# A change to a kernel

A Trainium2 kernel in Tile for eight cores. Each change is traced through the code before it is run; then its result is given, and at the end why.

## The inputs

From the reference program:

~~~python
kernel_name = 'mk_flamingo_gated_d1_seqx_r8_f49a71'
~~~

The reference program's inputs, by name, type and shape, before any split over the cores:

~~~text
x: bfloat16 [32, 64, 128]
ctx_1024: bfloat16 [32, 64, 128]
g_xattn: bfloat16 [1]
g_ffn: bfloat16 [1]
L0_xattn_wq: bfloat16 [128, 128]
L0_xattn_bq: bfloat16 [128]
L0_xattn_wk: bfloat16 [128, 128]
L0_xattn_bk: bfloat16 [128]
L0_xattn_wv: bfloat16 [128, 128]
L0_xattn_bv: bfloat16 [128]
L0_xattn_wo: bfloat16 [128, 128]
L0_xattn_bo: bfloat16 [128]
L0_ffn_Wr: bfloat16 [128, 8]
L0_ffn_br: bfloat16 [8]
L0_ffn_Wg: bfloat16 [8, 128, 512]
L0_ffn_Wu: bfloat16 [8, 128, 512]
L0_ffn_Wd: bfloat16 [8, 512, 128]
~~~

## The kernel

This version passes the check below.

~~~python
from concourse import mybir
BF = mybir.dt.bfloat16
F32 = mybir.dt.float32
ALU = mybir.AluOpType
ACT = mybir.ActivationFunctionType
AX = mybir.AxisListType
ET = mybir.EngineType
E_ = 8
D = 128
H = 512
SCALE = 8 ** -0.5
NEG = -3.0e38
def input_shard_spec():
    mesh = ("core_a", "core_b", "hbm")
    return {"x": (mesh, None, None), "ctx_1024": (mesh, None, None)}
def kernel(tc, ins, outs):
    nc = tc.nc
    out = outs[0]
    V, S, G, T, SP = nc.vector, nc.scalar, nc.gpsimd, nc.tensor, nc.sync
    with tc.sbuf_pool(name="c", bufs=1) as cp, tc.sbuf_pool(name="h", bufs=3) as hp_, tc.psum_pool(
        name="big", bufs=5
    ) as pb, tc.psum_pool(name="pm", bufs=3) as pm, tc.manual_schedule(
        engines={ET.PE, ET.Activation, ET.DVE, ET.Pool}
    ):
        x_sb = cp.tile([128, 2, D], BF, name="x_sb")
        c_sb = cp.tile([128, 2, D], BF, name="c_sb")
        wq = cp.tile([128, D], BF, name="wq")
        wk = cp.tile([128, D], BF, name="wk")
        wv = cp.tile([128, D], BF, name="wv")
        wo = cp.tile([128, D], BF, name="wo")
        bqk = cp.tile([128, 2], BF, name="bqk")
        rows = cp.tile([128, 2, D], BF, name="rows")
        bc = cp.tile([128, 10], BF, name="bc")
        wr_sb = cp.tile([128, E_], BF, name="wr_sb")
        wg = cp.tile([128, E_, H], BF, name="wg")
        wu = cp.tile([128, E_, H], BF, name="wu")
        wd = cp.tile([128, E_, 4, D], BF, name="wd")
        S.preload_act_table_set("natural_log_exp_and_others")
        G.memset(rows[:], 0.0)
        SP.dma_start(out=x_sb[:], in_=ins["x"].rearrange("(t s) q d -> (s q) t d", t=2))
        SP.dma_start(out=c_sb[:], in_=ins["ctx_1024"].rearrange("(t s) q d -> (s q) t d", t=2))
        SP.dma_start(out=wk[:], in_=ins["L0_xattn_wk"][:, :])
        SP.dma_start(out=wq[:], in_=ins["L0_xattn_wq"][:, :])
        SP.dma_start(out=bqk[:, 1:2], in_=ins["L0_xattn_bk"][:].unsqueeze(1))
        SP.dma_start(out=wv[:], in_=ins["L0_xattn_wv"][:, :])
        SP.dma_start(out=wo[:], in_=ins["L0_xattn_wo"][:, :])
        SP.dma_start(out=wr_sb[:], in_=ins["L0_ffn_Wr"][:, :])
        SP.dma_start(out=rows[0:1, 1, :], in_=ins["L0_xattn_bo"][:].unsqueeze(0))
        SP.dma_start(out=bc[:, 8:9], in_=ins["g_xattn"][:].unsqueeze(0).to_broadcast([128, 1]))
        SP.dma_start(out=bc[:, 9:10], in_=ins["g_ffn"][:].unsqueeze(0).to_broadcast([128, 1]))
        SP.dma_start(out=bc[:, 0:8], in_=ins["L0_ffn_br"][:].unsqueeze(0).to_broadcast([128, 8]))
        def load_w(which, e, n=2):
            s = slice(e, e + n)
            if which == "d":
                SP.dma_start(out=wd[:, s, :, :], in_=ins["L0_ffn_Wd"][s].rearrange("e (p c) d -> p e c d", c=4))
            else:
                dst, src = (wg, "L0_ffn_Wg") if which == "g" else (wu, "L0_ffn_Wu")
                SP.dma_start(out=dst[:, s, :], in_=ins[src][s].rearrange("e d h -> d e h"))
        for w in (("g", 0), ("g", 2), ("u", 0), ("g", 4, 4), ("u", 2), ("d", 0), ("u", 4), ("d", 2), ("u", 6), ("d", 4, 4)):
            load_w(*w)
        ident = cp.tile([128, 128], BF, name="ident")
        identf = cp.tile([128, 128], F32, name="identf")
        maskn = cp.tile([128, 64], BF, name="maskn")
        maskt = cp.tile([128, 64], BF, name="maskt")
        id64x = cp.tile([128, 64, 8], BF, name="id64x")
        kmask = cp.tile([128, 8], F32, name="kmask")
        kmx = cp.tile([128, 8, 64], BF, name="kmx")
        blk = cp.tile([128, 128], BF, name="blk")
        ones = cp.tile([128, 128], BF, name="ones")
        om = cp.tile([128, 128], BF, name="om")
        mhalf = cp.tile([128, 1], F32, name="mhalf")
        mone = cp.tile([128, 2], F32, name="mone")
        eps = cp.tile([128, 1], F32, name="eps")
        vx = cp.tile([128, 2, 16, 2, 9], BF, name="vx")
        V.memset(ident[:], 1.0)
        V.memset(maskn[:], 0.0)
        V.memset(maskt[:], 0.0)
        V.memset(mhalf[:], -0.5)
        V.memset(mone[:], -1.0)
        V.memset(eps[:], 1e-5)
        V.memset(blk[:], 0.0)
        V.memset(blk[0:64, 0:64], 1.0)
        V.memset(blk[64:128, 64:128], 1.0)
        V.memset(ones[:], 1.0)
        V.memset(om[:], 1.0 / 128)
        G.affine_select(out=ident[:], in_=ident[:], pattern=[[-1, 128]], compare_op=ALU.is_equal, fill=0.0, base=0, channel_multiplier=1)
        for m, sg_ in ((maskn, 1), (maskt, -1)):
            for h in range(2):
                sl = slice(64 * h, 64 * h + 64)
                G.affine_select(out=m[sl, :], in_=m[sl, :], pattern=[[-sg_, 64]], compare_op=ALU.is_ge, fill=NEG, base=0, channel_multiplier=sg_)
        G.dma_start(out=bqk[:, 0:1], in_=ins["L0_xattn_bq"][:].unsqueeze(1))
        G.dma_start(out=rows[0:1, 0, :], in_=ins["L0_xattn_bv"][:].unsqueeze(0))
        G.memset(vx[:], 0.0)
        for s2 in range(2):
            G.memset(vx[64 * s2 : 64 * s2 + 64, :, :, s2, 8], 1.0)
        V.tensor_tensor(
            out=id64x[:], in0=ident[:, 0:64].unsqueeze(2).to_broadcast([128, 64, 8]),
            in1=ident[:, 64:128].unsqueeze(2).to_broadcast([128, 64, 8]), op=ALU.add,
        )
        V.tensor_reduce(out=kmask[:], in_=ident[:].rearrange("p (r h j) -> p h r j", r=2, j=8), axis=AX.XY, op=ALU.max)
        V.tensor_copy(out=kmx[:], in_=kmask[:].unsqueeze(2).to_broadcast([128, 8, 64]))
        tps = {}
        smat = {}
        stm = {}
        def score_bank(t, b):
            if (t, b) not in smat:
                smat[t, b] = pb.tile([128, 8, 64], F32, name=f"s{t}{b}", tag="big")
            T.matmul(out=smat[t, b][:], lhsT=ident[:], rhs=maskn[:].unsqueeze(1).to_broadcast([128, 8, 64]), start=True, stop=False, skip_group_check=True)
        def score_t_bank(t, b):
            z = pb.tile([128, 64, 8], F32, name=f"st{t}{b}", tag="big")
            T.matmul(out=z[:], lhsT=ident[:], rhs=maskt[:].unsqueeze(2).to_broadcast([128, 64, 8]), start=True, stop=False, skip_group_check=True)
            stm[t, b] = z
        xn = cp.tile([128, 2, D], BF, name="xn")
        st = cp.tile([128, 2, 6], F32, name="st")
        mv = cp.tile([128, 2, 2], F32, name="mv")
        rs = cp.tile([128, 2, 1], F32, name="rs")
        wT = cp.tile([128, 3, 128], BF, name="wT")
        woP = cp.tile([128, 2, 128], BF, name="woP")
        cT = cp.tile([128, 2, 128], BF, name="cT")
        xnT = cp.tile([128, 2, 128], BF, name="xnT")
        kb = cp.tile([128, 4, 64], BF, name="kb")
        kbig = cp.tile([128, 4, 8, 64], BF, name="kbig")
        qT = cp.tile([128, 2, 128], BF, name="qT")
        bqkf = cp.tile([128, 2], F32, name="bqkf")
        def ln_sum(t, src, st_, mv_, between=None):
            V.bn_stats(out=st_[:, t, :], in_=src)
            if between:
                between()
            V.bn_aggr(out=mv_[:, t, :], in_=st_[:, t, :])
        def rstd_act(t, mv_, rs_):
            S.activation(out=rs_[:, t, :], in_=mv_[:, t, 1:2], func=ACT.Ln, bias=eps[:])
            S.activation(out=rs_[:, t, :], in_=rs_[:, t, :], func=ACT.Exp, scale=-0.5)
        def rstd_pool(t, mv_, rs_, early=True):
            (V if early else G).tensor_scalar(out=rs_[:, t, :], in0=mv_[:, t, 1:2], scalar1=1e-5, scalar2=None, op0=ALU.add)
            G.tensor_tensor(out=rs_[:, t, :], in0=rs_[:, t, :], in1=mhalf[:], op=ALU.pow)
        def w_t(i, w):
            pw = pm.tile([128, 128], BF, name="pw", tag="m")
            T.transpose(out=pw[:], in_=w[:], identity=ident[:])
            if i == 1:
                V.tensor_copy(out=wT[:, i, :], in_=pw[:])
            else:
                S.copy(out=wT[:, i, :], in_=pw[:])
        def wo_t_pe():
            tps["wo"] = pw = pm.tile([128, 2, 128], BF, name="pw", tag="m")
            for h2 in range(2):
                for s2 in range(2):
                    T.transpose(out=pw[64 * s2 : 64 * s2 + 64, h2, :], in_=wo[:, 64 * h2 : 64 * h2 + 64], identity=ident[:])
        def wo_t_cp():
            S.copy(out=woP[:], in_=tps["wo"][:])
        def norm1(t):
            V.tensor_scalar(out=xn[:, t, :], in0=x_sb[:, t, :], scalar1=mv[:, t, 0:1], scalar2=rs[:, t, :], op0=ALU.subtract, op1=ALU.mult)
        def xn_trans(t):
            pxn = pm.tile([128, 128], BF, name="pxn", tag="m")
            T.transpose(out=pxn[:], in_=xn[:, t, :], identity=ident[:])
            if t == 0:
                V.tensor_copy(out=xnT[:, t, :], in_=pxn[:])
            else:
                S.copy(out=xnT[:, t, :], in_=pxn[:])
        def warm(n):
            pz = pb.tile([128, 512], F32, name="pz", tag="big")
            T.matmul(out=pz[:, 0:n], lhsT=ident[:], rhs=kmx[:].rearrange("p a b -> p (a b)")[:, 0:n], start=True, stop=True)
        def q_proj(t):
            pq = pm.tile([128, 128], F32, name="pq", tag="m")
            T.matmul(out=pq[:], lhsT=wT[:, 1, :], rhs=xnT[:, t, :], start=True, stop=True)
            S.activation(out=qT[:, t, :], in_=pq[:], func=ACT.Identity, bias=bqkf[:, 0:1], scale=SCALE)
        def k_bias(t):
            S.activation(out=kb[:, 2 * t : 2 * t + 2], in_=pk[:, 2 * t : 2 * t + 2], func=ACT.Identity, bias=bqkf[:, 1:2])
        def k_mask(eng, ss):
            n = ss.stop - ss.start
            eng.tensor_tensor(out=kbig[:, ss], in0=kb[:, ss].unsqueeze(2).to_broadcast([128, n, 8, 64]), in1=kmx[:].unsqueeze(1).to_broadcast([128, n, 8, 64]), op=ALU.mult)
        def scores(t, b):
            r = slice(64 * b, 64 * b + 64)
            for s2 in range(2):
                T.matmul(
                    out=smat[t, b][64 * s2 : 64 * s2 + 64], lhsT=qT[r, t, 64 * s2 : 64 * s2 + 64],
                    rhs=kbig[r, 2 * t + s2, :, :], start=False, stop=True, skip_group_check=True,
                )
        def scores_t(t, b, h0=0, h1=8):
            r = slice(64 * b, 64 * b + 64)
            for hs in range(h0, h1):
                for s2 in range(2):
                    T.matmul(
                        out=stm[t, b][64 * s2 : 64 * s2 + 64, :, hs], lhsT=kbig[r, 2 * t + s2, hs, :],
                        rhs=qT[r, t, 64 * s2 : 64 * s2 + 64], start=False, stop=False, skip_group_check=True,
                    )
        score_bank(0, 0)
        score_bank(0, 1)
        score_t_bank(0, 0)
        score_t_bank(0, 1)
        ln_sum(0, x_sb[:, 0, :], st, mv)
        rstd_act(0, mv, rs)
        ln_sum(1, x_sb[:, 1, :], st, mv)
        pc = pm.tile([128, 2, 128], BF, name="pc", tag="m")
        for t in range(2):
            T.transpose(out=pc[:, t, :], in_=c_sb[:, t, :], identity=ident[:])
        V.tensor_copy(out=cT[:], in_=pc[:])
        w_t(0, wk)
        norm1(0)
        score_bank(1, 0)
        pwq = pm.tile([128, 128], BF, name="pwq", tag="m")
        T.transpose(out=pwq[:], in_=wq[:], identity=ident[:])
        pk = pm.tile([128, 4, 64], F32, name="pk", tag="m")
        T.matmul(out=pk[:], lhsT=wT[:, 0, :], rhs=cT[:].rearrange("p a (b c) -> p (a b) c", c=64), start=True, stop=True)
        V.tensor_copy(out=bqkf[:, 1:2], in_=bqk[:, 1:2])
        V.tensor_copy(out=wT[:, 1, :], in_=pwq[:])
        V.tensor_copy(out=identf[:], in_=ident[:])
        xn_trans(0)
        k_bias(0)
        k_bias(1)
        score_bank(1, 0)
        G.tensor_scalar(out=bqkf[:, 0:1], in0=bqk[:, 0:1], scalar1=SCALE, scalar2=None, op0=ALU.mult)
        rstd_pool(1, mv, rs)
        k_mask(V, slice(0, 2))
        q_proj(0)
        k_mask(G, slice(3, 4))
        norm1(1)
        w_t(2, wv)
        wo_t_pe()
        wo_t_cp()
        scores(0, 0)
        scores(0, 1)
        k_mask(V, slice(2, 3))
        xn_trans(1)
        pv = pm.tile([128, 2, 128], F32, name="pv", tag="m")
        T.matmul(out=pv[:], lhsT=ones[:], rhs=rows[:, 0:1, :].to_broadcast([128, 2, 128]), start=True, stop=False, skip_group_check=True)
        for t in range(2):
            T.matmul(out=pv[:, t, :], lhsT=cT[:, t, :], rhs=wT[:, 2, :], start=False, stop=t == 1, skip_group_check=True)
        nmx = cp.tile([128, 2, 2, 8], BF, name="nmx")
        pT = {}
        dgs = {}
        def row_max(t, b):
            V.tensor_reduce(out=nmx[:, t, b, :], in_=smat[t, b][:], axis=AX.X, op=ALU.max, negate=True)
        def max_diag(t, b):
            dgs[t, b] = dg = hp_.tile([128, 64, 8], BF, name="dg")
            V.tensor_tensor(out=dg[:], in0=id64x[:], in1=nmx[:, t, b, :].unsqueeze(1).to_broadcast([128, 64, 8]), op=ALU.mult)
        def sub_max(t, b):
            T.matmul(out=stm[t, b][:], lhsT=blk[:], rhs=dgs[t, b][:], start=False, stop=True, skip_group_check=True)
            pT[t, b] = cp.tile([128, 8, 64], BF, name=f"p{t}{b}")
        def exps(t, b, h0=0, h1=8):
            S.activation(out=pT[t, b][:, h0:h1], in_=stm[t, b][:, :, h0:h1].rearrange("p a c -> p c a"), func=ACT.Exp)
        def sub_exp(t, b):
            sub_max(t, b)
            exps(t, b)
        pos = {}
        def attend(t, b):
            if b == 0:
                pos[t] = pm.tile([128, 8, 2, 9], F32, name="po", tag="m")
            for hs in range(8):
                T.matmul(out=pos[t][64 * b : 64 * b + 64, hs], lhsT=pT[t, b][:, hs, :], rhs=vx[:, t, 8 * b + hs], start=True, stop=True)
        x1 = cp.tile([128, 2, D], F32, name="x1")
        wrc = cp.tile([128, E_], F32, name="wrc")
        ri = cp.tile([128, 2, 8, 2, 1], F32, name="ri")
        on = cp.tile([128, 2, 128], BF, name="on")
        oT = cp.tile([128, 2, 128], BF, name="oT")
        st2 = cp.tile([128, 2, 6], F32, name="st2")
        mv2 = cp.tile([128, 2, 2], F32, name="mv2")
        rs2 = cp.tile([128, 2, 1], F32, name="rs2")
        xn2 = cp.tile([128, 2, D], BF, name="xn2")
        xn2T = cp.tile([128, 2, 128], BF, name="xn2T")
        x1T = cp.tile([128, 2, 128], F32, name="x1T")
        xsT = cp.tile([128, 2, 4, 128], BF, name="xsT")
        lg = cp.tile([128, 2, E_], F32, name="lg")
        m8 = cp.tile([128, 2, 8], F32, name="m8")
        ex = cp.tile([128, 2, E_], F32, name="ex")
        sm = cp.tile([128, 2, 1], F32, name="sm")
        gt = cp.tile([128, 2, E_], BF, name="gt")
        gtf = cp.tile([128, 2, 4], F32, name="gtf")
        def o_recip(t):
            V.reciprocal(out=ri[:, t], in_=pos[t][:, :, :, 8:9])
        def o_norm(t):
            V.tensor_tensor(
                out=on[:, t].rearrange("p (s h c) -> p h s c", s=2, c=8), in0=pos[t][:, :, :, 0:8],
                in1=ri[:, t].to_broadcast([128, 8, 2, 8]), op=ALU.mult,
            )
        def o_trans_pe(t):
            tps["o", t] = pot = pm.tile([128, 128], BF, name="pot", tag="m")
            T.transpose(out=pot[:], in_=on[:, t, :], identity=ident[:])
        def o_trans_cp(t):
            V.tensor_copy(out=oT[:, t, :], in_=tps["o", t][:])
        def o_trans(t):
            o_trans_pe(t)
            o_trans_cp(t)
        pas = {}
        def o_bias(t):
            pas[t] = pm.tile([128, 128], F32, name="pa", tag="m")
            T.matmul(out=pas[t][:], lhsT=ones[:], rhs=rows[:, 1, :], start=True, stop=False, skip_group_check=True)
        def o_proj(t):
            for h2 in range(2):
                for s2 in range(2):
                    r = slice(64 * s2, 64 * s2 + 64)
                    T.matmul(out=pas[t][r, :], lhsT=oT[r, t, 64 * h2 : 64 * h2 + 64], rhs=woP[r, h2, :], start=False, stop=h2 == 1, skip_group_check=True)
        def add_attn(t):
            pa = pas[t]
            V.scalar_tensor_tensor(out=x1[:, t, :], in0=pa[:], scalar=tg[:, 0:1], in1=x_sb[:, t, :], op0=ALU.mult, op1=ALU.add)
        def x1_trans_pe(t):
            tps["x", t] = px1 = pm.tile([128, 128], F32, name="px1", tag="m")
            T.transpose(out=px1[:], in_=x1[:, t, :], identity=identf[:])
        def x1_trans_cp(t):
            if t == 0:
                V.tensor_copy(out=x1T[:, t, :], in_=tps["x", t][:])
            else:
                S.copy(out=x1T[:, t, :], in_=tps["x", t][:])
        def x1_trans(t):
            x1_trans_pe(t)
            x1_trans_cp(t)
        def norm2(t):
            V.tensor_scalar(out=xn2[:, t, :], in0=x1[:, t, :], scalar1=mv2[:, t, 0:1], scalar2=rs2[:, t, :], op0=ALU.subtract, op1=ALU.mult)
        def xn2_trans_pe(t):
            tps["n", t] = pn2 = pm.tile([128, 128], BF, name="pn2", tag="m")
            T.transpose(out=pn2[:], in_=xn2[:, t, :], identity=ident[:])
        def xn2_trans_cp(t):
            if t == 0:
                V.tensor_copy(out=xn2T[:, t, :], in_=tps["n", t][:])
            else:
                S.copy(out=xn2T[:, t, :], in_=tps["n", t][:])
        def xn2_trans(t):
            xn2_trans_pe(t)
            xn2_trans_cp(t)
        prs = {}
        mk = cp.tile([128, 2, E_], F32, name="mk")
        def logits_bank(t):
            prs[t] = pm.tile([128, E_], F32, name="pr", tag="m")
        def logits(t):
            if t not in prs:
                logits_bank(t)
            T.matmul(out=prs[t][:], lhsT=x1T[:, t, :], rhs=wrc[:], start=True, stop=True)
        def route_l(t):
            V.scalar_tensor_tensor(out=lg[:, t, :], in0=prs[t][:], scalar=rs2[:, t, :], in1=bc[:, 0:8], op0=ALU.mult, op1=ALU.add)
        def route_m0(t):
            V.max(out=m8[:, t, :], in_=lg[:, t, :])
        def route_m1(t):
            (V if t == 0 else G).tensor_scalar(out=sm[:, t, :], in0=m8[:, t, 0:1], scalar1=m8[:, t, 1:2], scalar2=-0.5, op0=ALU.add, op1=ALU.mult)
            S.activation(out=ex[:, t, :], in_=lg[:, t, :], func=ACT.Tanh, bias=sm[:, t, :])
        def route_m2(t):
            (V if t == 0 else G).tensor_scalar(out=mk[:, t, :], in0=lg[:, t, :], scalar1=m8[:, t, 1:2], scalar2=tg[:, 2:3], op0=ALU.is_ge, op1=ALU.mult)
        def route_m(t):
            route_m0(t)
            route_m1(t)
            route_m2(t)
        def route_g(t):
            V.scalar_tensor_tensor(out=gt[:, t, :], in0=ex[:, t, :], scalar=1.0, in1=mk[:, t, :], op0=ALU.add, op1=ALU.mult)
            G.tensor_copy(out=gtf[:, t, :], in_=gt[:, t, 0:4])
        pgs = {}
        gbs = {}
        def gates_pe(t):
            pgs[t] = pg = pm.tile([128, 4, 128], F32, name="pg", tag="m")
            for e in range(4):
                T.matmul(out=pg[:, e, :], lhsT=gt[:, t, 4 + e : 5 + e].to_broadcast([128, 128]), rhs=ident[:], start=True, stop=True)
        def gates_copy(t):
            gbs[t] = gb = hp_.tile([128, 4, 128], BF, name="gb")
            S.copy(out=gb[:], in_=pgs[t][:])
        def gates_scale(t, i):
            xb = xn2T[:, t, :].unsqueeze(1).to_broadcast([128, 2, 128])
            G.tensor_tensor(out=xsT[:, t, i : i + 2, :], in0=gbs[t][:, i : i + 2], in1=xb, op=ALU.mult)
        sgs = {}
        hhs = {}
        pys = {}
        every = [cp.tile([32, 8, 4, D], BF, name=f"every{t}") for t in range(2)]
        mine = [cp.tile([128, D], BF, name=f"mine{t}") for t in range(2)]
        gs = {}
        def gate_mm(t, e):
            wge = wg[:, e, :].rearrange("p (m c) -> p c m", c=4)
            gs[t, e] = g = pb.tile([128, 4, 128], F32, name="g", tag="big")
            for c in range(4):
                T.matmul(out=g[:, c, :], lhsT=wge[:, c, :], rhs=xn2T[:, t, :], start=True, stop=True)
        def gate_act(t, e):
            sg = hp_.tile([128, 4, 128], BF, name="sg", bufs=8)
            S.activation(out=sg[:], in_=gs[t, e][:], func=ACT.Silu)
            sgs[t, e] = sg
        def gate_proj(t, e):
            gate_mm(t, e)
            gate_act(t, e)
        def up_mul(t, e):
            hh = hp_.tile([128, 4, 128], BF, name="hh")
            V.tensor_tensor(out=hh[:], in0=sgs[t, e][:], in1=us[t, e][:], op=ALU.mult)
            hhs[t, e] = hh
        us = {}
        def up_proj(t, e):
            wue = wu[:, e, :].rearrange("p (m c) -> p c m", c=4)
            u = pb.tile([128, 4, 128], F32, name="u", tag="big")
            for c in range(4):
                T.matmul(out=u[:, c, :], lhsT=wue[:, c, :], rhs=xn2T[:, t, :] if e < 4 else xsT[:, t, e - 4, :], start=True, stop=True)
            us[t, e] = u
        def down_proj(t, e):
            if e == 0:
                pys[t] = pm.tile([128, 4, D], F32, name="py", tag="m")
            y = pys[t][:, e % 3 + 1 if e < 4 else 0, :]
            for c in range(4):
                T.matmul(out=y, lhsT=hhs[t, e][:, c, :], rhs=wd[:, e, c, :], start=e <= 4 and c == 0, stop=(e < 4 or e == E_ - 1) and c == 3)
        def add_expert(t, e):
            V.scalar_tensor_tensor(
                out=acc[:, t, :], in0=pys[t][:, e % 3 + 1, :], scalar=gtf[:, t, e : e + 1],
                in1=(acc if e else x1)[:, t, :], op0=ALU.mult, op1=ALU.add,
            )
        acc = cp.tile([128, 2, D], F32, name="acc")
        def vx_copy(s2):
            r = slice(64 * s2, 64 * s2 + 64)
            S.copy(out=vx[r, :, :, s2, 0:8], in_=pv[r].rearrange("p t (a c) -> p t a c", c=8))
        tg = cp.tile([128, 3], F32, name="tg")
        row_max(0, 0)
        scores_t(0, 0)
        vx_copy(0)
        q_proj(1)
        scores_t(0, 1)
        row_max(0, 1)
        vx_copy(1)
        max_diag(0, 0)
        score_bank(1, 1)
        max_diag(0, 1)
        scores(1, 0)
        row_max(1, 0)
        sub_exp(0, 0)
        sub_max(0, 1)
        exps(0, 1, 0, 4)
        exps(0, 1, 4, 8)
        score_t_bank(1, 0)
        pwr = pm.tile([128, E_], F32, name="pwr", tag="m")
        T.matmul(out=pwr[:], lhsT=om[:], rhs=wr_sb[:], start=True, stop=True)
        o_bias(0)
        scores(1, 1)
        max_diag(1, 0)
        attend(0, 0)
        attend(0, 1)
        row_max(1, 1)
        S.activation(out=tg[:, 0:2], in_=bc[:, 8:10], func=ACT.Exp, scale=2.0)
        G.tensor_scalar(out=tg[:, 0:2], in0=tg[:, 0:2], scalar1=1.0, scalar2=None, op0=ALU.add)
        G.tensor_tensor(out=tg[:, 0:2], in0=tg[:, 0:2], in1=mone[:], op=ALU.pow)
        G.tensor_scalar(out=tg[:, 0:2], in0=tg[:, 0:2], scalar1=-2.0, scalar2=1.0, op0=ALU.mult, op1=ALU.add)
        G.tensor_scalar(out=tg[:, 2:3], in0=tg[:, 1:2], scalar1=0.5, scalar2=None, op0=ALU.mult)
        o_recip(0)
        V.tensor_sub(out=wrc[:], in0=wr_sb[:], in1=pwr[:])
        o_norm(0)
        scores_t(1, 0)
        score_t_bank(1, 1)
        o_trans_pe(0)
        sub_exp(1, 0)
        max_diag(1, 1)
        o_trans_cp(0)
        scores_t(1, 1, 0, 4)
        o_proj(0)
        scores_t(1, 1, 4, 8)
        sub_exp(1, 1)
        add_attn(0)
        warm(256)
        x1_trans_pe(0)
        ln_sum(0, x1[:, 0, :], st2, mv2)
        x1_trans_cp(0)
        rstd_act(0, mv2, rs2)
        S.preload_act_table_set("silu_and_others")
        attend(1, 0)
        logits(0)
        attend(1, 1)
        norm2(0)
        route_l(0)
        xn2_trans_pe(0)
        warm(512)
        route_m0(0)
        o_recip(1)
        xn2_trans_cp(0)
        route_m1(0)
        gate_proj(0, 0)
        o_norm(1)
        route_m2(0)
        up_proj(0, 0)
        o_trans_pe(1)
        gate_proj(0, 1)
        route_g(0)
        o_trans_cp(1)
        up_proj(0, 1)
        gate_mm(0, 2)
        o_bias(1)
        o_proj(1)
        gates_pe(0)
        gate_act(0, 2)
        gates_copy(0)
        up_mul(0, 0)
        add_attn(1)
        up_proj(0, 2)
        ln_sum(1, x1[:, 1, :], st2, mv2, lambda: up_mul(0, 1))
        gate_proj(0, 3)
        x1_trans(1)
        logits_bank(1)
        gates_scale(0, 0)
        rstd_pool(1, mv2, rs2, False)
        up_mul(0, 2)
        down_proj(0, 0)
        up_proj(0, 3)
        gate_proj(0, 4)
        logits(1)
        down_proj(0, 1)
        add_expert(0, 0)
        route_l(1)
        norm2(1)
        route_m0(1)
        up_mul(0, 3)
        gate_proj(0, 5)
        up_proj(0, 4)
        xn2_trans(1)
        route_m1(1)
        route_m2(1)
        gates_scale(0, 2)
        down_proj(0, 2)
        add_expert(0, 1)
        up_mul(0, 4)
        gate_proj(0, 6)
        route_g(1)
        up_proj(0, 5)
        down_proj(0, 3)
        up_mul(0, 5)
        add_expert(0, 2)
        gate_proj(0, 7)
        up_proj(0, 6)
        gates_pe(1)
        gates_copy(1)
        gates_scale(1, 0)
        gates_scale(1, 2)
        down_proj(0, 4)
        up_mul(0, 6)
        add_expert(0, 3)
        gate_proj(1, 0)
        up_proj(0, 7)
        up_mul(0, 7)
        down_proj(0, 5)
        gate_proj(1, 1)
        gate_proj(1, 2)
        down_proj(0, 6)
        up_proj(1, 0)
        up_mul(1, 0)
        units = [(t, e) for t in range(2) for e in range(E_)]
        with tc.collective(replica_groups=[list(range(8))], shared_outs=[e[:] for e in every], sems=2) as cc:
            def finish(t):
                V.tensor_tensor(out=mine[t][:], in0=pys[t][:, 0, :], in1=acc[:, t, :], op=ALU.add)
                cc.remote_dma_broadcast_einops(every[t][:], mine[t][:].rearrange_multi_partition("(a b) f -> a b f", b=4), remote_sem=cc.sems[t], repeat="R a b f -> S a R b f")
            for n in range(7, 11):
                gate_proj(*units[n + 4])
                up_proj(*units[n + 2])
                up_mul(*units[n + 2])
                down_proj(*units[n])
                if n == 7:
                    finish(0)
                else:
                    add_expert(1, n - 8)
            up_proj(1, 5)
            up_mul(1, 5)
            gate_proj(1, 7)
            up_proj(1, 6)
            up_mul(1, 6)
            down_proj(1, 3)
            up_proj(1, 7)
            down_proj(1, 4)
            add_expert(1, 3)
            ue = cp.tile([128, 4, 128], BF, name="ue")
            hl = cp.tile([128, 4, 128], BF, name="hl")
            for i in range(2):
                c = slice(2 * i, 2 * i + 2)
                S.copy(out=ue[:, c], in_=us[1, 7][:, c])
                V.tensor_tensor(out=hl[:, c], in0=sgs[1, 7][:, c], in1=ue[:, c], op=ALU.mult)
            hhs[1, 7] = hl
            for e in range(5, 8):
                down_proj(1, e)
            finish(1)
            for t in range(2):
                cc.wait_inc(cc.sems[t], 16, acquire=[every[t][:]])
        ov = out.rearrange("(r t s) (a b) d -> t (s a) r (b d)", r=8, t=2, b=4)
        for t in range(2):
            SP.dma_start(out=ov[t], in_=every[t][:].rearrange("p r b d -> p r (b d)"))
~~~

## The check

Each version is built for the chip and then run in the instruction-level simulator with its race detector on. The run must end, and the outputs must be finite and agree with the reference within bounds. A version can fail by a data race, a semaphore race, a deadlock, NaN or inf, wrong values, a read of memory that it has not written, or a refusal by the build. The simulator fills memory that was never written with NaN and refuses most reads of bytes that still belong to an earlier tile. Tile gives a tile its slot at its first write; tiles of one tag take their slots in the order in which the code first writes them, while other ready work may be reordered; a deadlock over slots is found when the kernel is built.

## Change 1, to the kernel above

~~~diff
--- before.py
+++ after.py
@@ -258,13 +258,13 @@
         xn2 = cp.tile([128, 2, D], BF, name="xn2")
         xn2T = cp.tile([128, 2, 128], BF, name="xn2T")
         x1T = cp.tile([128, 2, 128], F32, name="x1T")
-        xsT = cp.tile([128, 2, 4, 128], BF, name="xsT")
+        xsT = cp.tile([128, 4, 128], BF, name="xsT")
         lg = cp.tile([128, 2, E_], F32, name="lg")
         m8 = cp.tile([128, 2, 8], F32, name="m8")
         ex = cp.tile([128, 2, E_], F32, name="ex")
         sm = cp.tile([128, 2, 1], F32, name="sm")
-        gt = cp.tile([128, 2, E_], BF, name="gt")
-        gtf = cp.tile([128, 2, 4], F32, name="gtf")
+        gt = cp.tile([128, 4], BF, name="gt")
+        gtf = cp.tile([128, 2, E_], F32, name="gtf")
         def o_recip(t):
             V.reciprocal(out=ri[:, t], in_=pos[t][:, :, :, 8:9])
         def o_norm(t):
@@ -329,29 +329,26 @@
         def route_m0(t):
             V.max(out=m8[:, t, :], in_=lg[:, t, :])
         def route_m1(t):
-            (V if t == 0 else G).tensor_scalar(out=sm[:, t, :], in0=m8[:, t, 0:1], scalar1=m8[:, t, 1:2], scalar2=-0.5, op0=ALU.add, op1=ALU.mult)
+            G.tensor_scalar(out=sm[:, t, :], in0=m8[:, t, 0:1], scalar1=m8[:, t, 1:2], scalar2=-0.5, op0=ALU.add, op1=ALU.mult)
             S.activation(out=ex[:, t, :], in_=lg[:, t, :], func=ACT.Tanh, bias=sm[:, t, :])
         def route_m2(t):
-            (V if t == 0 else G).tensor_scalar(out=mk[:, t, :], in0=lg[:, t, :], scalar1=m8[:, t, 1:2], scalar2=tg[:, 2:3], op0=ALU.is_ge, op1=ALU.mult)
-        def route_m(t):
-            route_m0(t)
-            route_m1(t)
-            route_m2(t)
+            G.tensor_scalar(out=mk[:, t, :], in0=lg[:, t, :], scalar1=m8[:, t, 1:2], scalar2=tg[:, 2:3], op0=ALU.is_ge, op1=ALU.mult)
         def route_g(t):
-            V.scalar_tensor_tensor(out=gt[:, t, :], in0=ex[:, t, :], scalar=1.0, in1=mk[:, t, :], op0=ALU.add, op1=ALU.mult)
-            G.tensor_copy(out=gtf[:, t, :], in_=gt[:, t, 0:4])
+            (G if t == 0 else V).scalar_tensor_tensor(out=gtf[:, t, :], in0=ex[:, t, :], scalar=1.0, in1=mk[:, t, :], op0=ALU.add, op1=ALU.mult)
+            if t == 1:
+                G.tensor_copy(out=gt[:, :], in_=gtf[:, t, 4:8])
         pgs = {}
         gbs = {}
-        def gates_pe(t):
-            pgs[t] = pg = pm.tile([128, 4, 128], F32, name="pg", tag="m")
+        def gates_pe():
+            pgs[1] = pg = pm.tile([128, 4, 128], F32, name="pg", tag="m")
             for e in range(4):
-                T.matmul(out=pg[:, e, :], lhsT=gt[:, t, 4 + e : 5 + e].to_broadcast([128, 128]), rhs=ident[:], start=True, stop=True)
-        def gates_copy(t):
-            gbs[t] = gb = hp_.tile([128, 4, 128], BF, name="gb")
-            S.copy(out=gb[:], in_=pgs[t][:])
-        def gates_scale(t, i):
-            xb = xn2T[:, t, :].unsqueeze(1).to_broadcast([128, 2, 128])
-            G.tensor_tensor(out=xsT[:, t, i : i + 2, :], in0=gbs[t][:, i : i + 2], in1=xb, op=ALU.mult)
+                T.matmul(out=pg[:, e, :], lhsT=gt[:, e : e + 1].to_broadcast([128, 128]), rhs=ident[:], start=True, stop=True)
+        def gates_copy():
+            gbs[1] = gb = hp_.tile([128, 4, 128], BF, name="gb", bufs=1)
+            S.copy(out=gb[:], in_=pgs[1][:])
+        def gates_scale(i):
+            xb = xn2T[:, 1, :].unsqueeze(1).to_broadcast([128, 2, 128])
+            G.tensor_tensor(out=xsT[:, i : i + 2, :], in0=gbs[1][:, i : i + 2], in1=xb, op=ALU.mult)
         sgs = {}
         hhs = {}
         pys = {}
@@ -379,19 +376,22 @@
             wue = wu[:, e, :].rearrange("p (m c) -> p c m", c=4)
             u = pb.tile([128, 4, 128], F32, name="u", tag="big")
             for c in range(4):
-                T.matmul(out=u[:, c, :], lhsT=wue[:, c, :], rhs=xn2T[:, t, :] if e < 4 else xsT[:, t, e - 4, :], start=True, stop=True)
+                T.matmul(out=u[:, c, :], lhsT=wue[:, c, :], rhs=xsT[:, e - 4, :] if gated(t, e) else xn2T[:, t, :], start=True, stop=True)
             us[t, e] = u
+        def gated(t, e):
+            return t == 1 and e >= 4
+        def y_slot(t, e):
+            return pys[t][:, e % 4 if t == 0 else (0 if e >= 4 else e % 3 + 1), :]
         def down_proj(t, e):
             if e == 0:
                 pys[t] = pm.tile([128, 4, D], F32, name="py", tag="m")
-            y = pys[t][:, e % 3 + 1 if e < 4 else 0, :]
+            g = gated(t, e)
             for c in range(4):
-                T.matmul(out=y, lhsT=hhs[t, e][:, c, :], rhs=wd[:, e, c, :], start=e <= 4 and c == 0, stop=(e < 4 or e == E_ - 1) and c == 3)
+                T.matmul(out=y_slot(t, e), lhsT=hhs[t, e][:, c, :], rhs=wd[:, e, c, :], start=c == 0 and (not g or e == 4), stop=c == 3 and (not g or e == 7))
         def add_expert(t, e):
-            V.scalar_tensor_tensor(
-                out=acc[:, t, :], in0=pys[t][:, e % 3 + 1, :], scalar=gtf[:, t, e : e + 1],
-                in1=(acc if e else x1)[:, t, :], op0=ALU.mult, op1=ALU.add,
-            )
+            ye = hp_.tile([128, D], F32, name="ye")
+            S.activation(out=ye[:], in_=y_slot(t, e), func=ACT.Copy, scale=gtf[:, t, e : e + 1])
+            G.tensor_tensor(out=acc[:, t, :], in0=ye[:], in1=(acc if e else x1)[:, t, :], op=ALU.add)
         acc = cp.tile([128, 2, D], F32, name="acc")
         def vx_copy(s2):
             r = slice(64 * s2, 64 * s2 + 64)
@@ -467,26 +467,25 @@
         route_g(0)
         o_trans_cp(1)
         up_proj(0, 1)
-        gate_mm(0, 2)
         o_bias(1)
         o_proj(1)
-        gates_pe(0)
-        gate_act(0, 2)
-        gates_copy(0)
+        gate_proj(0, 2)
         up_mul(0, 0)
         add_attn(1)
+        units = [(t, e) for t in range(2) for e in range(E_)]
         up_proj(0, 2)
         ln_sum(1, x1[:, 1, :], st2, mv2, lambda: up_mul(0, 1))
-        gate_proj(0, 3)
-        x1_trans(1)
+        rstd_pool(1, mv2, rs2, False)
+        gate_mm(0, 3)
+        x1_trans_pe(1)
+        gate_act(0, 3)
+        x1_trans_cp(1)
         logits_bank(1)
-        gates_scale(0, 0)
-        rstd_pool(1, mv2, rs2, False)
+        down_proj(0, 0)
         up_mul(0, 2)
-        down_proj(0, 0)
-        up_proj(0, 3)
         gate_proj(0, 4)
         logits(1)
+        up_proj(0, 3)
         down_proj(0, 1)
         add_expert(0, 0)
         route_l(1)
@@ -495,60 +494,68 @@
         up_mul(0, 3)
         gate_proj(0, 5)
         up_proj(0, 4)
-        xn2_trans(1)
+        xn2_trans_pe(1)
+        down_proj(0, 2)
+        xn2_trans_cp(1)
         route_m1(1)
         route_m2(1)
-        gates_scale(0, 2)
-        down_proj(0, 2)
         add_expert(0, 1)
         up_mul(0, 4)
         gate_proj(0, 6)
-        route_g(1)
         up_proj(0, 5)
         down_proj(0, 3)
+        route_g(1)
+        add_expert(0, 2)
         up_mul(0, 5)
-        add_expert(0, 2)
         gate_proj(0, 7)
         up_proj(0, 6)
-        gates_pe(1)
-        gates_copy(1)
-        gates_scale(1, 0)
-        gates_scale(1, 2)
         down_proj(0, 4)
+        add_expert(0, 3)
         up_mul(0, 6)
-        add_expert(0, 3)
         gate_proj(1, 0)
         up_proj(0, 7)
+        gates_pe()
+        gates_copy()
+        gates_scale(0)
+        down_proj(0, 5)
+        add_expert(0, 4)
         up_mul(0, 7)
-        down_proj(0, 5)
         gate_proj(1, 1)
+        up_proj(1, 0)
+        down_proj(0, 6)
+        gates_scale(2)
+        add_expert(0, 5)
+        up_mul(1, 0)
         gate_proj(1, 2)
-        down_proj(0, 6)
-        up_proj(1, 0)
-        up_mul(1, 0)
-        units = [(t, e) for t in range(2) for e in range(E_)]
+        gate_proj(1, 3)
+        up_proj(1, 1)
+        down_proj(0, 7)
+        add_expert(0, 6)
+        up_mul(1, 1)
         with tc.collective(replica_groups=[list(range(8))], shared_outs=[e[:] for e in every], sems=2) as cc:
             def finish(t):
-                V.tensor_tensor(out=mine[t][:], in0=pys[t][:, 0, :], in1=acc[:, t, :], op=ALU.add)
+                if t == 0:
+                    V.scalar_tensor_tensor(out=mine[t][:], in0=y_slot(0, 7), scalar=gtf[:, 0, 7:8], in1=acc[:, t, :], op0=ALU.mult, op1=ALU.add)
+                else:
+                    V.tensor_tensor(out=mine[t][:], in0=pys[t][:, 0, :], in1=acc[:, t, :], op=ALU.add)
                 cc.remote_dma_broadcast_einops(every[t][:], mine[t][:].rearrange_multi_partition("(a b) f -> a b f", b=4), remote_sem=cc.sems[t], repeat="R a b f -> S a R b f")
-            for n in range(7, 11):
+            for n in range(8, 11):
                 gate_proj(*units[n + 4])
                 up_proj(*units[n + 2])
+                down_proj(*units[n])
                 up_mul(*units[n + 2])
-                down_proj(*units[n])
-                if n == 7:
+                if n == 8:
                     finish(0)
-                else:
-                    add_expert(1, n - 8)
+                add_expert(*units[n])
             up_proj(1, 5)
             up_mul(1, 5)
             gate_proj(1, 7)
             up_proj(1, 6)
             up_mul(1, 6)
             down_proj(1, 3)
+            add_expert(1, 3)
             up_proj(1, 7)
             down_proj(1, 4)
-            add_expert(1, 3)
             ue = cp.tile([128, 4, 128], BF, name="ue")
             hl = cp.tile([128, 4, 128], BF, name="hl")
             for i in range(2):
~~~

### Trace

1. The diff, hunk by hunk.
   - `xsT` loses its t axis, `gt` becomes `[128, 4]` BF, and `gtf` becomes `[128, 2, E_]` F32.
   - `route_m1` and `route_m2` run on Pool for both t. `route_m` is deleted. `route_g(0)` runs on Pool and `route_g(1)` on Vector, writing `gtf`; `gt` is filled only for t=1.
   - `gates_pe`, `gates_copy` and `gates_scale` serve t=1 only, and `gb` has one buffer.
   - `up_proj` picks its operand through `gated`. `y_slot` gives t=0 the slots e % 4. `down_proj` has new start and stop flags.
   - `add_expert` becomes a Scalar Copy with pointer scale into `ye`, then a Pool add.
   - The schedule is reordered, `units` moves earlier, the loop runs 8..10, and `finish(0)` scales expert 7 itself.

2. Names and coverage. Is any removed name still called? The body calls `route_m0`, `route_m1` and `route_m2`, never `route_m`. `gated` and `y_slot` are defined after `up_proj` but before its first call. The remaining calls are `gates_pe()`, `gates_copy()`, `gates_scale(0)` and `gates_scale(2)`, which fit the new signatures. Before the loop the gate projections reach (1,3), the up projections (1,1) and the down projections (0,7). Loop n=8 does gate (1,4), up (1,2), down (1,0); n=9 does (1,5), (1,3), (1,1); n=10 does (1,6), (1,4), (1,2). The tail does up 5, gate 7, up 6, down 3, up 7, down 4 to 7. Each pair occurs once and each tile is made before its use.

3. Arithmetic for t=0. `gated(0, e)` is false, so `up_proj` reads plain `xn2T[:, 0]`, and each expert's result must be multiplied by its gate afterwards. `add_expert(0, 0..6)` multiplies by `gtf[:, 0, e]`, the first adding to `x1`, the rest to `acc`. `finish(0)` adds `y_slot(0, 7)` times `gtf[:, 0, 7:8]`. All eight appear once.

4. Arithmetic for t=1. Experts 0..3 use slots 1, 2, 3, 1 and are scaled by `gtf`. Experts 4..7 read `xsT[:, e - 4]`, scaled by gates from `gt` columns 0..3, which copy `gtf[:, 1, 4:8]`. They sum in slot 0, which `finish(1)` adds unscaled. No gate is applied twice.

5. PSUM flags. Can one start erase another group's sum? The Trainium skill's PSUM page says a starting matmul clears bits over the whole bank, not data, and an open group would then overwrite. For t=0 each expert is four consecutive matmuls starting at c=0 and stopping at c=3, so no group is open across another. For t=1, e=4 starts slot 0 and 5..7 continue it; `down_proj(1, 3)`, the last other start, is issued earlier on the in-order PE. The bits of slot 0 stay set through e=7.

6. Slot reuse inside `py`. Expert 4 overwrites slot 0 that `add_expert(0, 0)` reads; that read is emitted well before `down_proj(0, 4)`. Expert 7 overwrites slot 3 after `add_expert(0, 3)`, and `down_proj(1, 3)` overwrites slot 1 after `add_expert(1, 0)` at n=8. Does Scalar read the bank while PE writes another slot of it? PE and Scalar in one bank and quadrant would be a collision by the same page, but the tile framework orders same-bank accesses of two engines within a tensor. Those edges all run forward in code order.

7. Pool tag `m`, three slots. Around the change: `pot` is copied before `pa`; `pa` is read by `add_attn(1)` before `px1`; `px1` is copied before `py0`. While `py0` lives, `pr` is written and read by `route_l(1)`, then `pn2` is written and copied, then `pg` is written and copied, then `py1` is written at `down_proj(1, 0)`. At most two or three are live, and `finish(0)` follows without any further first write being needed. No cycle.

8. Tag `big`, five slots. Live tiles at the fullest points: u00 and u01 with g02; u02 with g03 before `gate_act(0, 3)`; u15 with g17 or u16 in the tail. Five are enough.

9. Tag `hh`, three slots. Through t=0 at most two are live at each `up_mul`, since from the third one on a `down_proj` intervenes. In the tail hh13, hh14 and hh15 are live when `up_mul(1, 6)` wants a fourth, before `down_proj(1, 3)` in the text. Is that a hang? The writer is on Vector; the release comes from PE. PE's remaining work before it is `gate_proj(1, 7)` and `up_proj(1, 6)`, which have `big` slots, and `down_proj(1, 3)`, which needs hh13 and the Scalar read of `add_expert(1, 2)`. Scalar there waits on no later Vector instruction: `gate_act(1, 7)` has sg room in eight, and `ye` is freed by Pool. PE proceeds and frees hh13, so Vector resumes.

10. Tags `ye` and `gb`. `ye` is written by Scalar and read by the Pool add emitted straight after; eleven uses over three slots only wait on Pool. Pool's waits at that time are `route_m2(1)`, and `gates_scale`, which needs `gates_copy` on Scalar issued earlier. `gb` is used once.

11. Pool chain for t=0: `route_m1(0)` needs `m8` from Vector; Scalar's Tanh needs `sm`; `route_g(0)` needs `ex` and `mk`; then `rstd_pool(1)` needs `mv2`. Vector reaches `mv2` through `up_mul(0, 0)`, `add_attn(1)` and `up_mul(0, 1)`, none of which now needs Pool beyond `tg`, emitted earlier, and the Tanh preceding Scalar's Silu work. No cycle. For t=1, `route_g(1)` on Vector waits for Pool and Scalar work emitted before it.

12. Operand legality. Every Pool operand touched is SBUF, so the ban on Pool touching PSUM holds. The Copy reads PSUM on Scalar with a `[128, 1]` F32 SBUF scale, which the Trainium skill's ScalarE page allows as a pointer operand. The Pool `scalar_tensor_tensor` is new; the skill does not say it is barred, and its operands are same-partition F32. `add_expert` stays F32.

13. Weighing. Values, slots and orders close. The riskiest new access is `y_slot` reuse in one bank between PE and the Scalar Copy; it closes through the reads in `add_expert` preceding the overwriting `down_proj`, with same-bank ordering. A remaining doubt is the new Pool and Copy operand forms at the build. The forecast is a pass.

Verdict before the run: it passes the check (chance of passing: 82 in 100).

### Result

The version was refused by the build.

~~~text
ValueError: I-500: Engine Pool is invalid for TensorScalarPtr instruction. Must be DVE. A scalar_tensor_tensor runs only on the Vector engine (DVE), and the compiler refuses the program. Use nc.vector.scalar_tensor_tensor
~~~

## Trying a fix

The build refuses a `TensorScalarPtr` instruction on Pool: I-500 says that a `scalar_tensor_tensor` must run on DVE, the Vector engine. The diff turned the `V.scalar_tensor_tensor` of `route_g` into `(G if t == 0 else V).scalar_tensor_tensor`, and `route_g(0)` is called once, so that call puts the form on Pool. Every other printed `scalar_tensor_tensor` (`add_attn`, `route_l`, `finish`) is already on `V`, and the Pool instructions in `route_m1`, `route_m2` and `add_expert` are `tensor_scalar` and `tensor_tensor`. The repair has to supply a legal engine for this one fused instruction or replace it. Putting it on `V` for both t keeps the F32 gates, the moved masks and the new accumulation. A Pool add followed by a Pool multiply would also serve, at one instruction more.

~~~diff
--- before.py
+++ after.py
@@ -335,5 +335,5 @@
             G.tensor_scalar(out=mk[:, t, :], in0=lg[:, t, :], scalar1=m8[:, t, 1:2], scalar2=tg[:, 2:3], op0=ALU.is_ge, op1=ALU.mult)
         def route_g(t):
-            (G if t == 0 else V).scalar_tensor_tensor(out=gtf[:, t, :], in0=ex[:, t, :], scalar=1.0, in1=mk[:, t, :], op0=ALU.add, op1=ALU.mult)
+            V.scalar_tensor_tensor(out=gtf[:, t, :], in0=ex[:, t, :], scalar=1.0, in1=mk[:, t, :], op0=ALU.add, op1=ALU.mult)
             if t == 1:
                 G.tensor_copy(out=gt[:, :], in_=gtf[:, t, 4:8])
~~~

The refused form now runs only on Vector. The new wait of Vector at `route_g(0)` needs `route_m2(0)` on Pool and the Tanh on Scalar, both emitted earlier and needing only earlier Vector results, so it closes no cycle. The main risk is a second fault that the refusal hid, such as the Scalar Copy with a pointer scale or a slot wait in the reordered schedule. The slot counts appear to close, so a pass is likely. Chance of passing: 85 in 100.

The patched version passed the check.

The run confirms that the patched version builds and passes the check; it was not run on a chip. The patch cures the fault for the check by placing the one refused instruction on Vector. It gives up the part of the change that moved `route_g(0)` to Pool, and Vector's later work, such as `o_trans_cp(1)`, now stands behind its wait for the Pool mask.

## Why change 1 failed

The case turns on which engine accepts an instruction, a rule that comes from the build's message. Before the change the `V.scalar_tensor_tensor` in `route_g` served both values of t, so no switch on t could place the fused form on another engine. Only its inputs from `route_m1` and `route_m2` depended on such a switch, and there it stood on `tensor_scalar`.

On a chip. The build refuses this version, so no program exists and nothing reaches a chip.

The trace in hindsight. Step 12 went wrong. It met the right instruction, "The Pool `scalar_tensor_tensor` is new", and closed it because no bar was known to it, with memory space and dtype standing in for engine support. The printed kernel offered a warning: all of its `scalar_tensor_tensor` calls are on `V`, while its `G` compute calls are `tensor_scalar`, `tensor_tensor`, `tensor_copy`, `memset` and `affine_select`; the switch `(V if t == 0 else G)` stands only on `tensor_scalar`. That pattern is a sign, not the rule. Step 13 kept the doubt but ranked a PSUM reuse above it.

Step 8 is right about the tiles it lists, which belong to separate moments, but these are not the fullest points of tag `big`. The score tiles fill all five slots before `row_max(0, 0)`: `score_bank(0, 0)`, `score_bank(0, 1)`, `score_t_bank(0, 0)`, `score_t_bank(0, 1)` and `score_bank(1, 0)`. The change leaves those lines alone, and the patched version built with five slots, so the conclusion that five are enough stands.

Step 10 lists the waits of Pool too shortly. While `ye` is in use, Pool also waits on Vector, in `route_m1(1)` for `m8` from `route_m0(1)`, and in the `G.tensor_copy` into `gt` for `route_g(1)`. Both Vector instructions are emitted earlier, and the patched version built, so its conclusion stands.

To carry over. When a change moves an instruction from Vector to Pool, check that Pool accepts that instruction itself, and not only that its operands lie in SBUF. For `scalar_tensor_tensor` the build's message says it does not.
